# A change to a kernel

A Trainium2 kernel in raw Bass. Each change is traced through the code before it is run; then its result is given, and at the end why.

## The inputs

From the reference program:

~~~python
kernel_name = 'mk_recurrent_d1_jaxref_r8_b58ba0'
_drawn_inputs = setup_inputs
def setup_inputs(seed: int=0):
    np.random.seed(seed)
    _w = jnp.asarray
    def _L0_attn_setup():
        import jax, jax.numpy as jnp
        import numpy as np
        EMBED_DIM = 256
        NUM_HEADS = 32
        HEAD_DIM = EMBED_DIM // NUM_HEADS
        BATCH = 2
        SEQ_LEN = 256
        key = jax.random.key(seed)
        ks = jax.random.split(key, 5)
        scale = 1.0 / np.sqrt(EMBED_DIM)
        x = jax.random.normal(ks[0], (BATCH, SEQ_LEN, EMBED_DIM), dtype=jnp.float32)
        Wq = jax.random.normal(ks[1], (EMBED_DIM, EMBED_DIM), dtype=jnp.float32) * scale
        Wk = jax.random.normal(ks[2], (EMBED_DIM, EMBED_DIM), dtype=jnp.float32) * scale
        Wv = jax.random.normal(ks[3], (EMBED_DIM, EMBED_DIM), dtype=jnp.float32) * scale
        Wo = jax.random.normal(ks[4], (EMBED_DIM, EMBED_DIM), dtype=jnp.float32) * scale
        return {'x': x, 'Wq': Wq, 'Wk': Wk, 'Wv': Wv, 'Wo': Wo}
    _L0_attn_in = _L0_attn_setup()
    def _L0_ffn_setup():
        import jax, jax.numpy as jnp
        import numpy as np
        N_GROUP = 8
        TOPK_GROUP = 3
        TOP_K = 6
        ROUTED_SCALE = 1.0
        key = jax.random.key(seed)
        ks = jax.random.split(key, 8)
        B, S, H, I, E = (2, 256, 256, 128, 32)
        SI = 2 * I
        s = 0.02
        return {'hidden_states': jax.random.normal(ks[0], (B, S, H), jnp.float32), 'gate_weight': jax.random.normal(ks[1], (E, H), jnp.float32) * s, 'w1': jax.random.normal(ks[2], (E, I, H), jnp.float32) * s, 'w2': jax.random.normal(ks[3], (E, H, I), jnp.float32) * s, 'w3': jax.random.normal(ks[4], (E, I, H), jnp.float32) * s, 'sw1': jax.random.normal(ks[5], (SI, H), jnp.float32) * s, 'sw2': jax.random.normal(ks[6], (H, SI), jnp.float32) * s, 'sw3': jax.random.normal(ks[7], (SI, H), jnp.float32) * s}
    _L0_ffn_in = _L0_ffn_setup()
    _d = {'L0_attn_x': _L0_attn_in['x'], 'L0_attn_Wq': _L0_attn_in['Wq'], 'L0_attn_Wk': _L0_attn_in['Wk'], 'L0_attn_Wv': _L0_attn_in['Wv'], 'L0_attn_Wo': _L0_attn_in['Wo'], 'L0_ffn_gate_weight': _L0_ffn_in['gate_weight'], 'L0_ffn_w1': _L0_ffn_in['w1'], 'L0_ffn_w2': _L0_ffn_in['w2'], 'L0_ffn_w3': _L0_ffn_in['w3'], 'L0_ffn_sw1': _L0_ffn_in['sw1'], 'L0_ffn_sw2': _L0_ffn_in['sw2'], 'L0_ffn_sw3': _L0_ffn_in['sw3']}
    _x0 = _d['L0_attn_x']
    _d['L0_attn_x'] = jax.random.normal(jax.random.fold_in(jax.random.key(seed), 1), (8, 512, 256), dtype=_x0.dtype)
    del _x0
    return _d
def setup_inputs(seed=0):
    import zlib
    import numpy as np
    out = dict(_drawn_inputs(seed))
    spreads = {}
    factors = {'L0_attn_Wq': 7.196,
     'L0_attn_Wk': 7.267,
     'L0_attn_Wv': 7.167,
     'L0_attn_Wo': 7.189,
     'L0_ffn_gate_weight': 8.0,
     'L0_ffn_w1': 8.0,
     'L0_ffn_w2': 8.0,
     'L0_ffn_w3': 8.0,
     'L0_ffn_sw1': 7.606,
     'L0_ffn_sw2': 7.551,
     'L0_ffn_sw3': 7.53}
    for name, (base, spread) in spreads.items():
        noise = np.random.default_rng([zlib.crc32(name.encode()), seed]).standard_normal(out[name].shape)
        drawn = base * np.exp(spread * noise) if base else spread * noise
        out[name] = jnp.asarray(drawn.astype(out[name].dtype))
    for name, factor in factors.items():
        out[name] = (out[name] * factor).astype(out[name].dtype)
    return out
~~~

## The kernel

This version passes the check below. Parts that the changes do not touch are left out, as marked.

~~~python
from contextlib import ExitStack
import numpy as np
import concourse.bass as bass
from concourse import mybir
ALU = mybir.AluOpType
ACT = mybir.ActivationFunctionType
F32 = mybir.dt.float32
BF16 = mybir.dt.bfloat16
F16 = mybir.dt.float16
I32 = mybir.dt.int32
I16 = mybir.dt.int16
AX_X = mybir.AxisListType.X
P = 128
B, S, H = 8, 512, 256
T = B * S
TILES = T // P
TB = S // P
HC = H // P
E, I, SI = 32, 128, 256
GROUPS, TOP_GROUPS, TOP_K = 8, 3, 6
PER_GROUP = E // GROUPS
HEAD_DIM = 8
SCALE = 1.0 / float(np.sqrt(HEAD_DIM))
EPS = 1e-5
XN_RING = 3
BATCH_ROWS = TB * TOP_K
WEXP = HC * 2 * I + H
PART = 256
EB = E // B
HALF = EB // 2
X_UP, W_UP = 256.0, 64.0
PARTS = ((0, 0), (0, 1), (1, 0))
SHARED = ((0, 0), (1, 0), (0, 1))
SLOT_TILES = T * TOP_K // P + E
PAIRS, DEEP = SLOT_TILES // 2, 6
RING = 2 * DEEP
FIELDS, FIELD = 6, 5
WORDS = -(-SLOT_TILES // FIELDS)
GATHERS = TILES * TOP_K
GATHER_PAIRS = GATHERS // 2
GATH_RING = 16
BEHIND = 4 * DEEP + 2
SLOTS = SLOT_TILES * P
FIRST_PAGES = tuple(-(-((t + 1) * TOP_K + E - 1) // 4) * 4 for t in range(TB))
WARM = 28
# ... lines 46 to 49 left out
def in_steps(*stages):
    for s in range(min(-lead for _, lead, _ in stages), max(n - lead for _, lead, n in stages)):
        for stage, lead, n in stages:
            if 0 <= s + lead < n:
                stage(s + lead)
def gated_attention_moe(nc, x, wq, wk_, wvT, wo, gwT, wexp, sw13T, sw2T, out):
    with ExitStack() as ctx:
        def sb(name, shape, dt=F32):
            return ctx.enter_context(nc.sbuf_tensor(name, shape, dt))
        def sem(name):
            return ctx.enter_context(nc.semaphore(name))
        def sems(name, n):
            return [sem(f"{name}{i}") for i in range(n)]
        slots_d = nc.dram_tensor("slots_d", [SLOTS, H], F32).ap()
        ysh_d = nc.dram_tensor("ysh_d", [T, H], F32).ap()
        table_d = nc.dram_tensor("table_d", [2 * WORDS], I16).ap()
        x_b, ysh_b = (a.rearrange("(b t p) c -> b p t c", t=TB, p=P) for a in (x, ysh_d))
        x_t, ysh_t, out_t = (a.rearrange("(t p) c -> t p c", p=P) for a in (x, ysh_d, out))
# ... lines 68 to 70 left out
        early = sb("early", [P, 9632])
        def carve(n, dt=F32):
            places["at"] += n
            v = early[:, places["at"] - n:places["at"]]
            return v if dt == F32 else v.bitcast(dt)
        def chunks(v, c=HC):
            return v.rearrange("p (c n) -> p c n", c=c)
        xn = [chunks(carve(TB * H), TB) for _ in range(XN_RING)]
        xnT = [chunks(carve(HC * S)) for _ in range(2)]
        w_q, w_k, w_vT, w_o, sw2 = (chunks(carve(HC * H)) for _ in range(5))
        raw_at = (2 * TB * H, 2 * HC * S + XN_RING * TB * H + 5 * HC * H)
        raw_last = [early[:, at:at + HALF * WEXP].rearrange("p (e c) -> p e c", e=HALF) for at in raw_at]
        sw13_raw = w_all[:, (E - 2) * WEXP:(E - 2) * WEXP + 2 * HC * SI]
        sw13 = sb("sw13", [P, 2, 2, HC, SI], F16)
# ... lines 85 to 87 left out
        ident = sb("ident", [P, P])
        tri = sb("tri", [P, P], BF16)
        ones = sb("ones", [P, P], BF16)
        work = sb("work", [P, 9 * 512 + 1024])
        def part(at, n, c=None):
            return chunks(work[:, at:at + n], c) if c else work[:, at:at + n]
        g_s, a_s, p_s, r_s, m_s = (part(512 * k, 512, HC) for k in range(5))
        silu_s = [part(2560 + 512 * k, 512) for k in range(2)]
        hT_s = part(3584, 1024, HC)
        y_s = part(4608, 1024, TB)
        mx, nmx, rsum, rinv = (sb(n, [P, HC]) for n in ("mx", "nmx", "rsum", "rinv"))
        slot = part(0, RING * H, RING)
        at = RING * H
        xT = [part(at + 2 * H * k, 2 * H).bitcast(F16).rearrange("p (s h c n) -> p s h c n", s=2, h=2, c=HC)
              for k in range(2)]
        at += 4 * H
        silu_e, h_e = ([part(at + (2 * n + k) * 2 * I, 2 * I, 2) for k in range(2)] for n in range(2))
        at += 8 * I
        hT_e = [part(at + 2 * P * k, 2 * P).bitcast(F16).rearrange("p (s h n) -> p s h n", s=2, h=2) for k in range(2)]
        at += 4 * P
        assert at <= work.shape[1]
        gath = early[:, 0:GATH_RING * H].rearrange("p (k c) -> p k c", k=GATH_RING)
        at = raw_at[0] + HALF * WEXP
        w_packed = early[0:1, at:at + WORDS]
        assert at + WORDS <= GATH_RING * H <= XN_RING * TB * H + HC * S
        at = XN_RING * TB * H + HC * S
        y_e = early[:, at:at + RING * H].rearrange("p (k c) -> p k c", k=DEEP)
        at += RING * H
        x_l, ysh_l, g_l, o_l = ([early[:, at + (2 * n + k) * H:at + (2 * n + k + 1) * H] for k in range(2)] for n in range(4))
# ... lines 117 to 141 left out
        at = places["at"] - BATCH_ROWS * E - 5 * gfull - 7 * full
# ... lines 143 to 155 left out
        ps = ctx.enter_context(nc.psum_tensor("ps", [P, 8, 512], F32))
# ... lines 157 to 170 left out
        s_xn = sem("s_xn")
# ... lines 172 to 190 left out
        s_zero = sem("s_zero")
        s_first_pads = sems("s_first_pads", TB)
        s_pads = sems("s_pads", B)
        s_disp = sems("s_disp", XN_RING)
        s_g_ps, s_a_ps, s_s_ps, s_r_ps, s_m_ps = (sem(f"s_{n}_ps") for n in "gasrm")
        s_g, s_a, s_p, s_r, s_m = (sem(f"s_{n}") for n in "gaprm")
        s_ab_ps = sem("s_ab_ps")
# ... lines 198 to 206 left out
        s_ri = sem("s_ri")
        s_ysh = sems("s_ysh", 2)
        s_slot = sems("s_slot", DEEP)
        s_eT_ps, s_eab_ps, s_ehT_ps, s_ey_ps = (sem(n) for n in ("s_eT_ps", "s_eab_ps", "s_ehT_ps", "s_ey_ps"))
        s_eThi, s_eT, s_esilu, s_eh = (sem(n) for n in ("s_eThi", "s_eT", "s_esilu", "s_eh"))
        s_ehThi, s_ehT, s_ey = (sem(n) for n in ("s_ehThi", "s_ehT", "s_ey"))
        s_store = sems("s_store", DEEP)
        s_gath = sems("s_gath", GATH_RING)
        s_xl, s_yshl, s_out = (sems(n, 2) for n in ("s_xl", "s_yshl", "s_out"))
        s_acc, s_gate, s_sg, s_o = (sem(n) for n in ("s_acc", "s_gate", "s_sg", "s_o"))
        def turned_half(v, n):
            return v[:, :, 2 * n * P:(2 * n + 2) * P]
        def turned_psum(n):
            return chunks(ps[:, 2 + n, :])
        def count_bank(b):
            return 2 if b == 0 else 5
# ... lines 223 to 225 left out
        def raw_weights(b):
            return w_all[:, (b + 1) * (EB * WEXP):(b + 2) * (EB * WEXP)].rearrange("p (e c) -> p e c", e=EB)
        def rank_of(at):
            return at - at % TOP_K + TOP_K - 1 - at % TOP_K
        def up(p):
            return ps[:, 2 + p % 2, :].rearrange("p (h w n) -> p h w n", h=2, w=2)
        def rows_of(b):
            return s_all[:, b * TB * H:(b + 1) * TB * H]
        block = ctx.enter_context(nc.Block())
        ENG = mybir.EngineType
        @block.sync
        def _(sp):
            def load_x(b):
                sp.dma_start(rows_of(b).rearrange("p (t c) -> p t c", c=H), x_b[b]).then_inc(s_x[b], 16)
# ... lines 240 to 262 left out
                             pad[:].unsqueeze(1).to_broadcast([P, to - at, H])).then_inc(s_pads[b], 16)
                at = to
            sp.wait_ge(s_h, (B - 1) * HC + 1)
            sp.wait_ge(s_disp[2], 16 * BATCH_ROWS * 2)
            sp.wait_ge(s_at, 2 * (B - 1))
            for k in range(2):
                at = ((B - 1) * EB + k * HALF) * WEXP
# ... lines 270 to 272 left out
            with nc.allow_non_contiguous_dma(reason="a small table"):
                sp.dma_start(table_d.unsqueeze(1), table[0:2 * WORDS, :]).then_inc(s_table_d, 16)
            sp.wait_ge(s_table_d, 16)
            sp.dma_start(w_packed.bitcast(I16), table_d.unsqueeze(0)).then_inc(s_tables, 16)
            sp.wait_ge(s_tables, 16)
            for k, n in enumerate((3, 3, 2)):
                sp.wait_ge(s_disp[k], 16 * BATCH_ROWS * n)
            sp.wait_ge(s_at, 2 * B)
            for k in range(2):
                sp.wait_ge(s_ysh[k], 16 * (B // 2))
            sp.wait_ge(s_wlo, B * EB)
            def rows_of_pair(p):
                return slots_d[p * (2 * P):(p + 1) * (2 * P), :].rearrange("(h p) c -> p h c", p=P)
            def load_slots(p):
                k = p % DEEP
                if p >= DEEP:
                    sp.wait_ge(s_eT_ps, p - DEEP + 1)
                sp.dma_start(slot[:, 2 * k:2 * k + 2, :], rows_of_pair(p)).then_inc(s_slot[k], 16)
            def store_y(p):
                sp.wait_ge(s_ey, p + 1)
                sp.dma_start(rows_of_pair(p), y_e[:, p % DEEP, :].rearrange("p (h c) -> p h c", h=2)).then_inc(
                    s_store[p % DEEP], 16)
            def load_shared(q):
# ... lines 296 to 316 left out
        def _(pool):
            pool.memset(ident[:], 0.0).then_inc(s_const, 1)
            pool.memset(pad[:], 0.0).then_inc(s_const, 1)
            pool.memset(tri[:], 1.0).then_inc(s_const, 1)
            pool.memset(ones[:], 1.0).then_inc(s_const, 1)
            for r in (restart, restart4, restart8):
                pool.memset(r[:], 1.0).then_inc(s_const, 1)
            pool.iota(tile_i[:], pattern=[[P, 3]], base=0, channel_multiplier=3 * P).then_inc(s_const, 1)
            pool.wait_ge(s_const, 8)
            pool.affine_select(out=ident[:], in_=ident[:], compare_op=ALU.not_equal, fill=1.0,
                               base=0, pattern=[[-1, P]], channel_multiplier=1).then_inc(s_const, 1)
            pool.affine_select(out=tri[:], in_=tri[:], compare_op=ALU.is_gt, fill=0.0,
                               base=0, pattern=[[1, P]], channel_multiplier=-1).then_inc(s_const, 1)
            for r, n in ((restart, E), (restart4, TB), (restart8, GROUPS)):
                pool.memset(r[:].rearrange("p (t e) -> p t e", e=n)[:, :, 0:1], 0.0).then_inc(s_const, 1)
            def let_pass(b, n):
                nxt = b + 1 < B
                due = {4: (s_s_ps, b + 1), 8: (s_y_ps, 2 * b + 1), 10: (s_r_ps, b + 1), 12: (s_y_ps, 2 * b + 2),
                       14: (s_m_ps, b + 1), 18: (s_at_ps, 2 * b + 2)}
                if nxt:
                    due.update({2: (s_xt_ps, 2 * b + 4), 6: (s_lg_ps, b + 2), 16: (s_cnt, b + 2),
                                20: (s_ab_ps, HC * b + HC + 1), 22: (s_a_ps, b + 2)})
                if b == 0:
                    n -= 4
                if n in due:
                    pool.wait_ge(*due[n])
            for b in range(B):
                pool.wait_ge(s_xn, b * TB + TB)
                pool.wait_ge(s_slots, b + 1)
                if b >= 1:
                    pool.wait_ge(s_pads[b], 16)
                for t in range(TB):
                    if b == 0:
                        pool.wait_ge(s_first_pads[t], 16)
                    for k in range(TOP_K):
                        at = b * BATCH_ROWS + t * TOP_K + k
                        let_pass(b, t * TOP_K + k)
                        pool.indirect_dma_start(slots_d[:, :], bass.IndirectOffsetOnAxis(ap=slot_at[:, at:at + 1], axis=0),
                                                xn[b % XN_RING][:, t, :], None).then_inc(s_disp[b % XN_RING], 16)
            stored = 0
            for at in range(GATHERS):
                pages = at + E
                complete = min(-(-pages // 2), PAIRS)
                for pair in range(stored, complete):
                    pool.wait_ge(s_store[pair % DEEP], 16 * (pair // DEEP + 1))
                stored = complete
                if at >= GATH_RING:
                    pool.wait_ge(s_acc, at - GATH_RING + 1)
                ahead = at // 2 + 20
                if at % 2 == 0:
                    pool.wait_ge(s_eab_ps, min(ahead + 1, PAIRS))
                else:
                    pool.wait_ge(s_ehT_ps, min(ahead, PAIRS))
                pool.indirect_dma_start(gath[:, at % GATH_RING, :], None, slots_d[:, :],
                                        bass.IndirectOffsetOnAxis(ap=slot_at[:, rank_of(at):rank_of(at) + 1], axis=0),
                                        bounds_check=SLOTS - 1, oob_is_err=False).then_inc(s_gath[at % GATH_RING], 16)
        @block.scalar
        def _(act):
            act.dma_start(g_w[:], gwT.rearrange("(c p) n -> p c n", p=P)).then_inc(s_gw, 16)
            def root(b):
                act.wait_ge(s_var, b + 1)
                act.activation(std[:], var[:], ACT.Sqrt).then_inc(s_std, 1)
            def normal(b, n):
                act.wait_ge(s_rstd, b)
                if b >= XN_RING:
                    act.wait_ge(s_disp[b % XN_RING], 16 * BATCH_ROWS * (b // XN_RING))
                    act.wait_ge(s_g_ps, (b - XN_RING + 1) * HC)
                for t in (2 * n, 2 * n + 1):
                    act.activation(xn[b % XN_RING][:, t, :], rows_of(b)[:, t * H:(t + 1) * H], ACT.Identity,
                                   bias=shift[:, t:t + 1], scale=rstd[:, t:t + 1]).then_inc(s_xn, 1)
            def weights_of_rows(b):
                act.wait_ge(s_ri, b + 1)
                for c in range(HC):
                    act.activation(p_s[:, c, :], p_s[:, c, :], ACT.Copy, scale=rinv[:, c:c + 1]).then_inc(s_p, 1)
            def turned(b):
                for n in range(2):
                    act.wait_ge(s_xt_ps, b * 2 + n + 1)
                    act.activation(turned_half(xnT[b % 2], n), turned_psum(n), ACT.Copy).then_inc(s_xt, 1)
            def gate_scores(b):
                act.wait_ge(s_lg_ps, b + 1)
                if b >= 1:
                    act.wait_ge(s_shift, b)
                act.activation(logits, ps[:, 4, 0:full], ACT.Copy).then_inc(s_lg, 1)
                for n in range(2):
                    act.activation(turned_half(xnT16[:, 0], n), turned_psum(n), ACT.Copy, scale=X_UP).then_inc(s_xthi, 1)
                act.wait_ge(s_shift, b + 1)
                act.activation(expd, shifted, ACT.Exp).then_inc(s_exp, 1)
                if b + 1 < B:
                    root(b + 1)
# ... lines 406 to 410 left out
            def high_weights_last():
                act.wait_ge(s_wlast, 32)
                act.wait_ge(s_wlo, (B - 1) * EB)
                for k in range(2):
                    act.activation(weights_of(B - 1, 0)[:, k * HALF:(k + 1) * HALF], raw_last[k], ACT.Copy,
                                   scale=W_UP).then_inc(s_whi, 1)
            def gram(b):
                act.wait_ge(s_g_ps, b * HC + HC)
                act.activation(g_s, chunks(ps[:, 0, :]), ACT.Copy).then_inc(s_g, 1)
            def batch(b):
                last = b == B - 1
                if not last:
                    act.dma_start(w_all[:, (b + 1) * (EB * WEXP):(b + 2) * (EB * WEXP)],
                                  wexp[:, b * (EB * WEXP):(b + 1) * (EB * WEXP)]).then_inc(s_wexp, 16)
                act.wait_ge(s_a_ps, b + 1)
                act.activation(a_s, chunks(ps[:, 1, :]), ACT.Copy).then_inc(s_a, 1)
                for m in range(HC):
                    act.wait_ge(s_ab_ps, b * HC + m + 1)
                    act.activation(silu_s[m], ps[:, 4 + 2 * m, :], ACT.Silu, scale=1.0 / (X_UP * W_UP)).then_inc(s_silu, 1)
                if not last:
                    turned(b + 1)
                act.wait_ge(s_nmx, b + 1)
                for c in range(HC):
                    act.activation(p_s[:, c, :], ps[:, 0, c * H:(c + 1) * H], ACT.Exp, bias=nmx[:, c:c + 1],
                                   scale=SCALE, accum_out=rsum[:, c:c + 1]).then_inc(s_ex, 1)
                if not last:
                    gate_scores(b + 1)
                weights_of_rows(b)
                if last:
                    high_weights_last()
                for n in range(2):
                    if n == 0 and b == 0:
                        for t in range(TB):
                            act.wait_ge(s_first_pads[t], 16)
                    elif n == 0:
                        act.wait_ge(s_ysh[(b - 1) % 2], 16 * ((b - 1) // 2) + 16)
                    act.wait_ge(s_y_ps, b * 2 + n + 1)
                    act.activation(y_s[:, 2 * n:2 * n + 2, :],
                                   ps[:, 6 + n, :].rearrange("p (t c) -> p t c", c=H), ACT.Copy).then_inc(s_y, 1)
                    if n == 0:
                        act.wait_ge(s_r_ps, b + 1)
                        act.activation(r_s, chunks(ps[:, 1, :]), ACT.Copy).then_inc(s_r, 1)
                act.wait_ge(s_y, b * 2 + 2)
                act.dma_start(ysh_b[b], y_s).then_inc(s_ysh[b % 2], 16)
                if b + 2 < B:
                    normal(b + 2, 0)
                act.wait_ge(s_m_ps, b + 1)
                act.activation(m_s, chunks(ps[:, 1, :]), ACT.Copy).then_inc(s_m, 1)
                if b + 2 < B:
                    normal(b + 2, 1)
                if not last:
                    gram(b + 1)
                for n in range(2):
                    act.wait_ge(s_at_ps, b * 2 + n + 1)
                    act.activation(rows_of(b)[:, n * 2 * H:(n + 1) * 2 * H], ps[:, 2 + n, :], ACT.Copy).then_inc(s_at, 1)
                if not last:
                    high_weights(b)
# ... lines 468 to 470 left out
            root(0)
            act.wait_ge(s_sw_raw, 16)
            act.activation(sw13[:, 0].rearrange("p w c n -> p (w c n)"), sw13_raw, ACT.Copy, scale=W_UP).then_inc(s_swhi, 1)
            turned(0)
            act.activation(nmx[:, 0:1], pad[:, 0:1], ACT.Exp).then_inc(s_warm, 1)
            gate_scores(0)
            gram(0)
            for n in range(2):
                normal(1, n)
            for b in range(B):
                batch(b)
            def high_rows(p):
                if p >= 2:
                    act.wait_ge(s_eab_ps, p - 1)
                act.wait_ge(s_eT_ps, p + 1)
                act.activation(xT[p % 2][:, 0].rearrange("p h c n -> p (h c n)"), ps[:, 0, :], ACT.Copy,
                               scale=X_UP).then_inc(s_eThi, 1)
            def silu(p):
                if p >= 2:
                    act.wait_ge(s_eh, p - 1)
                act.wait_ge(s_eab_ps, p + 1)
                act.activation(silu_e[p % 2], up(p)[:, :, 0, :], ACT.Silu,
                               scale=1.0 / (X_UP * W_UP)).then_inc(s_esilu, 1)
            def gate(q):
                if q % 3 == 2:
                    t = q // 3
# ... lines 497 to 500 left out
            def turned_hidden(p):
                if p >= 2:
                    act.wait_ge(s_ey_ps, p - 1)
                act.wait_ge(s_ehT_ps, p + 1)
                act.activation(hT_e[p % 2][:, 0].rearrange("p h n -> p (h n)"), ps[:, 4 + p % 2, 0:2 * P],
                               ACT.Copy).then_inc(s_ehThi, 1)
            def evict(p):
                if p >= DEEP:
                    act.wait_ge(s_store[p % DEEP], p // DEEP * 16)
                act.wait_ge(s_ey_ps, p + 1)
                act.activation(y_e[:, p % DEEP, :], ps[:, 6 + p % 2, :], ACT.Copy).then_inc(s_ey, 1)
            in_steps((high_rows, 2, PAIRS), (silu, 1, PAIRS), (gate, -BEHIND, GATHER_PAIRS), (turned_hidden, 0, PAIRS),
                     (evict, -1, PAIRS))
        @block.tensor
        def _(pe):
            pe.wait_ge(s_const, 13)
            def turn(b):
                for n in range(2):
                    pe.wait_ge(s_xn, b * TB + 2 * n + 2)
                    if n == 0 and b >= 2:
                        pe.wait_ge(s_at, b * 2 - 2)
# ... lines 522 to 564 left out
            def gram(b, m):
                for t in range(TB):
                    mm = pe.matmul(ps[:, 0, m * H:(m + 1) * H], xn[b % XN_RING][:, t, m * P:(m + 1) * P],
                                   xn[b % XN_RING][:, t, :], start=(t == 0), stop=(t == TB - 1))
                mm.then_inc(s_g_ps, 1)
            def batch(b):
                last = b == B - 1
                pe.wait_ge(s_lg, b + 1)
                if b >= 1:
                    pe.wait_ge(s_pos, b + 1)
                pe.wait_ge(s_xtlo, b * 2 + 2)
                shared_up(0)
                if b == 0:
                    count(b)
                pe.wait_ge(s_g, b + 1)
                if b >= 1:
                    pe.wait_ge(s_m, b)
                product(1, g_s, w_k, s_a_ps)
                if b >= 1:
                    pe.wait_ge(s_y, b * 2)
                shared_up(1)
                if not last:
                    turn(b + 1)
                pe.wait_ge(s_a, b + 1)
                product(0, w_q, a_s, s_s_ps)
                if not last:
                    gate(b + 1)
                pe.wait_ge(s_h, b * HC + HC)
                half_by_tile(0, 6, hT_s, sw2, s_y_ps)
                pe.wait_ge(s_p, b * HC + HC)
                product(1, p_s, w_o, s_r_ps)
                half_by_tile(1, 6, hT_s, sw2, s_y_ps)
                pe.wait_ge(s_r, b + 1)
                product(1, w_vT, r_s, s_m_ps)
                if not last:
                    gram(b + 1, 0)
                    gram(b + 1, 1)
                    count(b + 1)
                pe.wait_ge(s_m, b + 1)
                if not last:
                    pe.wait_ge(s_xtlo, b * 2 + 4)
                else:
                    pe.wait_ge(s_at, b * 2)
                for n in range(2):
                    half_by_tile(n, 2, xnT[b % 2], m_s, s_at_ps)
# ... lines 610 to 626 left out
            def weights_at(tile):
                word, n = packed[tile // FIELDS], tile % FIELDS
                return ((word >> (16 * (n // 3) + FIELD * (n % 3))) & (E - 1)) * (2 * WEXP)
            def turn_rows(p):
                if p >= 1:
                    pe.wait_ge(s_eT, p)
                pe.wait_ge(s_slot[p % DEEP], p // DEEP * 16 + 16)
                for h in range(2):
                    for c in range(HC):
                        mm = pe.transpose(ps[:, 0, (h * HC + c) * P:(h * HC + c + 1) * P],
                                          slot[:, 2 * (p % DEEP) + h, c * P:(c + 1) * P], ident[:])
                mm.then_inc(s_eT_ps, 1)
            def hidden(p):
                pe.wait_ge(s_eT, p + 1)
                if p >= 2:
                    pe.wait_ge(s_eh, p - 1)
                for h in range(2):
                    at = weights_at(2 * p + h)
                    for k in range(HC):
                        for n, (x_low, w_low) in enumerate(SHARED):
                            mm = pe.matmul(ps[:, 2 + p % 2, h * 2 * I:(h + 1) * 2 * I], xT[p % 2][:, x_low, h, k, :],
                                           w16[:, bass.ds(at + (w_low * WEXP + k * 2 * I), 2 * I)],
                                           start=(n == 0 and k == 0), stop=(n == 2 and k == HC - 1))
                mm.then_inc(s_eab_ps, 1)
            def turn_hidden(p):
                pe.wait_ge(s_eh, p + 1)
                if p >= 2:
                    pe.wait_ge(s_ehT, p - 1)
# ... lines 655 to 657 left out
            def expert_out(p):
# ... lines 659 to 661 left out
                for h in range(2):
                    at = weights_at(2 * p + h)
                    for n, (h_low, w_low) in enumerate(SHARED):
                        mm = pe.matmul(ps[:, 6 + p % 2, h * H:(h + 1) * H], hT_e[p % 2][:, h_low, h, :],
                                       w16[:, bass.ds(at + (w_low * WEXP + HC * 2 * I), H)],
                                       start=(n == 0), stop=(n == 2))
                mm.then_inc(s_ey_ps, 1)
            in_steps((turn_hidden, 0, PAIRS), (expert_out, -1, PAIRS), (turn_rows, 3, PAIRS), (hidden, 2, PAIRS))
        @block.vector
        def _(dve):
            links = {"n": 0}
            def then(ins):
                links["n"] += 1
                ins.then_inc(s_chain, 1)
                dve.wait_ge(s_chain, links["n"])
            def spread_of(b):
# ... lines 678 to 687 left out
            def spread_root(b):
                dve.wait_ge(s_std, b + 1)
                then(dve.reciprocal(rough[:], std[:]))
                then(dve.tensor_tensor(newt[:], rough[:], rough[:], ALU.mult))
                then(dve.tensor_tensor(newt[:], newt[:], var[:], ALU.mult))
                then(dve.tensor_scalar(newt[:], newt[:], -0.5, 1.5, ALU.mult, ALU.add))
                then(dve.tensor_tensor(rstd[:], rough[:], newt[:], ALU.mult))
            def normal(b):
                for t in range(TB):
                    dve.tensor_scalar(xn[b][:, t, :], rows_of(b)[:, t * H:(t + 1) * H],
                                      mv[:, t, 0:1], rstd[:, t:t + 1], ALU.subtract, ALU.mult).then_inc(s_xn, 1)
            def moved_mean():
                dve.scalar_tensor_tensor(shift[:], mv[:, :, 0], -1.0, rstd[:], ALU.mult, ALU.mult).then_inc(s_rstd, 1)
            def by(v, n):
                return v.rearrange("p (t e) -> p t e", e=n)
            def spread(v, n):
                return v.unsqueeze(2).to_broadcast([P, v.shape[1], n])
            def every_tile(v):
                return v.unsqueeze(1).to_broadcast([P, TB, E])
# ... lines 707 to 718 left out
            def route(b):
                dve.wait_ge(s_lg, b + 1)
                then(dve.tensor_reduce(row1[:], by(logits, E), AX_X, ALU.max))
                dve.tensor_tensor(by(shifted, E), by(logits, E), spread(row1[:], E), ALU.subtract).then_inc(s_shift, 1)
                for n in range(2):
                    dve.wait_ge(s_xthi, b * 2 + n + 1)
                    dve.scalar_tensor_tensor(turned_half(xnT16[:, 1], n), turned_psum(n), X_UP, turned_half(xnT16[:, 0], n),
                                             ALU.mult, ALU.subtract).then_inc(s_xtlo, 1)
                dve.wait_ge(s_exp, b + 1)
                then(dve.tensor_reduce(row2[:], by(expd, E), AX_X, ALU.add))
                then(dve.reciprocal(row3[:], row2[:]))
                then(dve.tensor_tensor(by(scores, E), by(expd, E), spread(row3[:], E), ALU.mult))
                then(dve.tensor_reduce(gs, scores.rearrange("p (n g) -> p n g", g=PER_GROUP), AX_X, ALU.max))
                choose(gs, GROUPS, TOP_GROUPS, ggt, geq, gpref, gsel, restart8[:])
                then(dve.tensor_tensor(masked.rearrange("p (n g) -> p n g", g=PER_GROUP),
                                       scores.rearrange("p (n g) -> p n g", g=PER_GROUP),
                                       gsel.unsqueeze(2).to_broadcast([P, gfull, PER_GROUP]), ALU.mult))
                choose(masked, E, TOP_K, gt, eq, pref, sel, restart[:])
                dve.tensor_copy(sel16[:], sel).then_inc(s_sel, 1)
            def place(b):
                def by_expert(v):
                    return v.rearrange("p (e t) -> p e t", t=TB)
                def by_tile(v):
                    return v.rearrange("p (e t) -> p t e", t=TB)
# ... lines 743 to 779 left out
                then(ins)
                dve.tensor_scalar(slot_at[:, b * BATCH_ROWS:(b + 1) * BATCH_ROWS].rearrange("p (t k) -> p t k", k=TOP_K),
                                  top8[:, :, 0:TOP_K], -1.0, None, ALU.add).then_inc(s_slots, 1)
            def weigh(b):
                to = wk[:, b * BATCH_ROWS:(b + 1) * BATCH_ROWS]
                ranked = by_rank.rearrange("p (t k e) -> p t k e", t=TB, k=TOP_K)
                def every_rank(v):
                    return by(v, E).unsqueeze(2).to_broadcast([P, TB, TOP_K, E])
                for t in range(0, TB, 2):
                    dve.tensor_tensor(ranked[:, t:t + 2], every_rank(pos)[:, t:t + 2],
                                      top8[:, t:t + 2, 0:TOP_K].unsqueeze(3).to_broadcast([P, 2, TOP_K, E]), ALU.is_equal)
                then(dve.tensor_tensor(wts, masked, sel, ALU.mult))
                dve.tensor_reduce(row1[:], by(wts, E), AX_X, ALU.add)
                dve.tensor_tensor(ranked[:, 0:2], ranked[:, 0:2], every_rank(wts)[:, 0:2], ALU.mult)
                then(dve.tensor_tensor(ranked[:, 2:4], ranked[:, 2:4], every_rank(wts)[:, 2:4], ALU.mult))
                then(dve.tensor_scalar(row2[:], row1[:], 1e-20, W_UP, ALU.add, ALU.mult))
                dve.reciprocal(row3[:], row2[:])
                then(dve.tensor_reduce(to, by(by_rank, E), AX_X, ALU.add))
                then(dve.tensor_tensor(by(to, TOP_K), by(to, TOP_K), spread(row3[:], TOP_K), ALU.mult))
# ... lines 799 to 812 left out
            def hidden(b, m):
                dve.wait_ge(s_silu, b * HC + m + 1)
                dve.scalar_tensor_tensor(hT_s[:, m, :], ps[:, 5 + 2 * m, :], 1.0 / (X_UP * W_UP), silu_s[m],
                                         ALU.mult, ALU.mult).then_inc(s_h, 1)
# ... lines 817 to 822 left out
            def low_weights(b):
                dve.wait_ge(s_whi, b + 1)
                for e in range(EB):
                    low_part(weights_of(b, 1)[:, e], raw_weights(b)[:, e], weights_of(b, 0)[:, e])
            def low_weights_last():
                for k in range(2):
                    dve.wait_ge(s_whi, B + k)
                    for e in range(HALF):
                        low_part(weights_of(B - 1, 1)[:, k * HALF + e], raw_last[k][:, e],
                                 weights_of(B - 1, 0)[:, k * HALF + e])
            def batch(b):
                hidden(b, 0)
                hidden(b, 1)
                dve.wait_ge(s_s_ps, b + 1)
                dve.tensor_reduce(mx[:], chunks(ps[:, 0, :]), AX_X, ALU.max).then_inc(s_mx, 1)
                dve.wait_ge(s_mx, b + 1)
                dve.tensor_scalar(nmx[:], mx[:], -SCALE, None, ALU.mult).then_inc(s_nmx, 1)
                if b == 0:
                    weigh(0)
                if b + 2 < B:
                    spread_of(b + 2)
                dve.wait_ge(s_ex, b * HC + HC)
                dve.reciprocal(rinv[:], rsum[:]).then_inc(s_ri, 1)
                if b == B - 1:
                    low_weights(b - 1)
                    page_table()
                    low_weights_last()
                    return
                route(b + 1)
                if b >= 1:
                    low_weights(b - 1)
                if b + 2 < B:
                    spread_root(b + 2)
                    moved_mean()
                place(b + 1)
                weigh(b + 1)
            dve.memset(y_s, 0.0).then_inc(s_zero, 1)
            spread_of(0)
            spread_root(0)
            normal(0)
            dve.wait_ge(s_swhi, 1)
            dve.scalar_tensor_tensor(sw13[:, 1].rearrange("p w c n -> p (w c n)"), sw13_raw, W_UP,
                                     sw13[:, 0].rearrange("p w c n -> p (w c n)"), ALU.mult, ALU.subtract).then_inc(s_swlo, 1)
            spread_of(1)
            dve.wait_ge(s_const, 13)
# ... lines 868 to 870 left out
                dve.memset(v[:, :, 0:1], 0.0)
            dve.memset(steps[:, 0:1], 0.0)
            route(0)
            spread_root(1)
            moved_mean()
            place(0)
            for b in range(B):
                batch(b)
            def sums(q):
                t, k = q // 3, q // 3 % 2
                if q % 3 == 0:
# ... lines 882 to 892 left out
            def finish(t):
                k = t % 2
                dve.wait_ge(s_gate, t + 1)
                dve.tensor_tensor(g_l[k], g_l[k], s_all[:, t * H:(t + 1) * H], ALU.mult).then_inc(s_sg, 1)
                dve.wait_ge(s_sg, t + 1)
                dve.wait_ge(s_xl[k], 16 * (t // 2) + 16)
                if t >= 2:
                    dve.wait_ge(s_out[k], 16 * (t // 2))
                dve.tensor_tensor(o_l[k], g_l[k], x_l[k], ALU.add).then_inc(s_o, 1)
            def low_rows(p):
                dve.wait_ge(s_eThi, p + 1)
                dve.scalar_tensor_tensor(xT[p % 2][:, 1].rearrange("p h c n -> p (h c n)"), ps[:, 0, :], X_UP,
                                         xT[p % 2][:, 0].rearrange("p h c n -> p (h c n)"),
                                         ALU.mult, ALU.subtract).then_inc(s_eT, 1)
            def hidden_rows(p):
                dve.wait_ge(s_esilu, p + 1)
                if p >= 2:
                    dve.wait_ge(s_ehT_ps, p - 1)
                dve.scalar_tensor_tensor(h_e[p % 2], up(p)[:, :, 1, :], 1.0 / (X_UP * W_UP),
                                         silu_e[p % 2], ALU.mult, ALU.mult).then_inc(s_eh, 1)
            def low_hidden(p):
                dve.wait_ge(s_ehThi, p + 1)
                dve.tensor_tensor(hT_e[p % 2][:, 1].rearrange("p h n -> p (h n)"), ps[:, 4 + p % 2, 0:2 * P],
                                  hT_e[p % 2][:, 0].rearrange("p h n -> p (h n)"), ALU.subtract).then_inc(s_ehT, 1)
            in_steps((sums, -BEHIND, GATHER_PAIRS), (low_rows, 2, PAIRS), (hidden_rows, 1, PAIRS), (low_hidden, 0, PAIRS))
            finish(TILES - 1)
def kernel(L0_attn_x, L0_attn_Wq, L0_attn_Wk, L0_attn_Wv, L0_attn_Wo, L0_ffn_gate_weight, L0_ffn_w1, L0_ffn_w2,
           L0_ffn_w3, L0_ffn_sw1, L0_ffn_sw2, L0_ffn_sw3):
    import concourse.bacc as bacc
    from concourse.bass_utils import run_bass_kernel_spmd as run
    def lay(a):
        return np.ascontiguousarray(a)
    a = {
        "x": lay(np.asarray(L0_attn_x).reshape(T, H)),
        "wq": lay(np.asarray(L0_attn_Wq)),
        "wk": lay(np.asarray(L0_attn_Wk)),
        "wvT": lay(np.asarray(L0_attn_Wv).T),
        "wo": lay(np.asarray(L0_attn_Wo)),
        "gwT": lay(np.asarray(L0_ffn_gate_weight).T),
    }
    w13 = np.stack([np.asarray(L0_ffn_w1), np.asarray(L0_ffn_w3)])
    w13 = w13.reshape(2, E, I, HC, P).transpose(4, 1, 3, 0, 2).reshape(P, E, HC * 2 * I)
    w2 = np.asarray(L0_ffn_w2).transpose(2, 0, 1)
    a["wexp"] = lay(np.concatenate([w13, w2], axis=2).reshape(P, E * WEXP))
    a["sw13T"] = lay(np.stack([np.asarray(L0_ffn_sw1).T, np.asarray(L0_ffn_sw3).T]))
    a["sw2T"] = lay(np.asarray(L0_ffn_sw2).T)
    nc = bacc.Bacc("TRN2", target_bir_lowering=False, num_devices=1)
    aps = [nc.dram_tensor(f"in_{n}", v.shape, mybir.dt.from_np(v.dtype), kind="ExternalInput").ap() for n, v in a.items()]
    out = nc.dram_tensor("out", (T, H), F32, kind="ExternalOutput").ap()
    gated_attention_moe(nc, *aps, out)
    r = run(nc, [{f"in_{n}": v for n, v in a.items()}], core_ids=[0])
    return r.results[0]["out"].reshape(B, S, H)
~~~

## The check

Each version is built for the chip and then run in the instruction-level simulator with its race detector on. The run must end, and the outputs must be finite and agree with the reference within bounds. A version can fail by a data race, a semaphore race, a deadlock, NaN or inf, wrong values, a read of memory that it has not written, or a refusal by the build. The simulator fills memory that was never written with NaN and refuses most reads of bytes that still belong to an earlier tile.

## Change 1, to the kernel above

~~~diff
--- before.py
+++ after.py
@@ -22,7 +22,7 @@
 HEAD_DIM = 8
 SCALE = 1.0 / float(np.sqrt(HEAD_DIM))
 EPS = 1e-5
-XN_RING = 3
+XN_RING = 2
 BATCH_ROWS = TB * TOP_K
 WEXP = HC * 2 * I + H
 PART = 256
@@ -61,6 +61,7 @@
         def sems(name, n):
             return [sem(f"{name}{i}") for i in range(n)]
         slots_d = nc.dram_tensor("slots_d", [SLOTS, H], F32).ap()
+        slots16_d = slots_d.bitcast(F16)
         ysh_d = nc.dram_tensor("ysh_d", [T, H], F32).ap()
         table_d = nc.dram_tensor("table_d", [2 * WORDS], I16).ap()
         x_b, ysh_b = (a.rearrange("(b t p) c -> b p t c", t=TB, p=P) for a in (x, ysh_d))
@@ -75,10 +76,11 @@
             return v if dt == F32 else v.bitcast(dt)
         def chunks(v, c=HC):
             return v.rearrange("p (c n) -> p c n", c=c)
-        xn = [chunks(carve(TB * H), TB) for _ in range(XN_RING)]
+        split_0 = carve(TB * H)
+        xn = [chunks(carve(TB * H), TB) for _ in range(XN_RING)][::-1]
         xnT = [chunks(carve(HC * S)) for _ in range(2)]
         w_q, w_k, w_vT, w_o, sw2 = (chunks(carve(HC * H)) for _ in range(5))
-        raw_at = (2 * TB * H, 2 * HC * S + XN_RING * TB * H + 5 * HC * H)
+        raw_at = (XN_RING * TB * H, 2 * HC * S + (1 + XN_RING) * TB * H + 5 * HC * H)
         raw_last = [early[:, at:at + HALF * WEXP].rearrange("p (e c) -> p e c", e=HALF) for at in raw_at]
         sw13_raw = w_all[:, (E - 2) * WEXP:(E - 2) * WEXP + 2 * HC * SI]
         sw13 = sb("sw13", [P, 2, 2, HC, SI], F16)
@@ -91,16 +93,16 @@
         work = sb("work", [P, 9 * 512 + 1024])
         def part(at, n, c=None):
             return chunks(work[:, at:at + n], c) if c else work[:, at:at + n]
-        g_s, a_s, p_s, r_s, m_s = (part(512 * k, 512, HC) for k in range(5))
-        silu_s = [part(2560 + 512 * k, 512) for k in range(2)]
-        hT_s = part(3584, 1024, HC)
-        y_s = part(4608, 1024, TB)
+        g_s, a_s, p_s = (part(512 * k, 512, HC) for k in range(3))
+        r_s, m_s = a_s, p_s
+        silu_s = [part(1536 + 512 * k, 512) for k in range(2)]
+        hT_s = part(2560, 1024, HC)
+        y_s = part(3584, 1024, TB)
+        split = [v.rearrange("p (t c) -> p t c", t=TB) for v in (split_0, part(4608, 1024))]
+        split16 = [v.bitcast(F16).rearrange("p (t s c) -> p t s c", t=TB, s=2) for v in (split_0, part(4608, 1024))]
         mx, nmx, rsum, rinv = (sb(n, [P, HC]) for n in ("mx", "nmx", "rsum", "rinv"))
-        slot = part(0, RING * H, RING)
+        xT = part(0, RING * H).bitcast(F16).rearrange("p (k c n) -> p k c n", k=DEEP, c=2 * HC)
         at = RING * H
-        xT = [part(at + 2 * H * k, 2 * H).bitcast(F16).rearrange("p (s h c n) -> p s h c n", s=2, h=2, c=HC)
-              for k in range(2)]
-        at += 4 * H
         silu_e, h_e = ([part(at + (2 * n + k) * 2 * I, 2 * I, 2) for k in range(2)] for n in range(2))
         at += 8 * I
         hT_e = [part(at + 2 * P * k, 2 * P).bitcast(F16).rearrange("p (s h n) -> p s h n", s=2, h=2) for k in range(2)]
@@ -109,8 +111,8 @@
         gath = early[:, 0:GATH_RING * H].rearrange("p (k c) -> p k c", k=GATH_RING)
         at = raw_at[0] + HALF * WEXP
         w_packed = early[0:1, at:at + WORDS]
-        assert at + WORDS <= GATH_RING * H <= XN_RING * TB * H + HC * S
-        at = XN_RING * TB * H + HC * S
+        assert at + WORDS <= GATH_RING * H <= (1 + XN_RING) * TB * H + HC * S
+        at = (1 + XN_RING) * TB * H + HC * S
         y_e = early[:, at:at + RING * H].rearrange("p (k c) -> p k c", k=DEEP)
         at += RING * H
         x_l, ysh_l, g_l, o_l = ([early[:, at + (2 * n + k) * H:at + (2 * n + k + 1) * H] for k in range(2)] for n in range(4))
@@ -191,6 +193,7 @@
         s_zero = sem("s_zero")
         s_first_pads = sems("s_first_pads", TB)
         s_pads = sems("s_pads", B)
+        s_split_hi, s_split = sem("s_split_hi"), sem("s_split")
         s_disp = sems("s_disp", XN_RING)
         s_g_ps, s_a_ps, s_s_ps, s_r_ps, s_m_ps = (sem(f"s_{n}_ps") for n in "gasrm")
         s_g, s_a, s_p, s_r, s_m = (sem(f"s_{n}") for n in "gaprm")
@@ -207,8 +210,8 @@
         s_ri = sem("s_ri")
         s_ysh = sems("s_ysh", 2)
         s_slot = sems("s_slot", DEEP)
-        s_eT_ps, s_eab_ps, s_ehT_ps, s_ey_ps = (sem(n) for n in ("s_eT_ps", "s_eab_ps", "s_ehT_ps", "s_ey_ps"))
-        s_eThi, s_eT, s_esilu, s_eh = (sem(n) for n in ("s_eThi", "s_eT", "s_esilu", "s_eh"))
+        s_eab_ps, s_ehT_ps, s_ey_ps = (sem(n) for n in ("s_eab_ps", "s_ehT_ps", "s_ey_ps"))
+        s_esilu, s_eh = (sem(n) for n in ("s_esilu", "s_eh"))
         s_ehThi, s_ehT, s_ey = (sem(n) for n in ("s_ehThi", "s_ehT", "s_ey"))
         s_store = sems("s_store", DEEP)
         s_gath = sems("s_gath", GATH_RING)
@@ -263,7 +266,8 @@
                              pad[:].unsqueeze(1).to_broadcast([P, to - at, H])).then_inc(s_pads[b], 16)
                 at = to
             sp.wait_ge(s_h, (B - 1) * HC + 1)
-            sp.wait_ge(s_disp[2], 16 * BATCH_ROWS * 2)
+            sp.wait_ge(s_split, B - 1)
+            sp.wait_ge(s_g_ps, (B - 1) * HC)
             sp.wait_ge(s_at, 2 * (B - 1))
             for k in range(2):
                 at = ((B - 1) * EB + k * HALF) * WEXP
@@ -275,8 +279,8 @@
             sp.wait_ge(s_table_d, 16)
             sp.dma_start(w_packed.bitcast(I16), table_d.unsqueeze(0)).then_inc(s_tables, 16)
             sp.wait_ge(s_tables, 16)
-            for k, n in enumerate((3, 3, 2)):
-                sp.wait_ge(s_disp[k], 16 * BATCH_ROWS * n)
+            for k in range(XN_RING):
+                sp.wait_ge(s_disp[k], 16 * BATCH_ROWS * (B // XN_RING))
             sp.wait_ge(s_at, 2 * B)
             for k in range(2):
                 sp.wait_ge(s_ysh[k], 16 * (B // 2))
@@ -286,8 +290,8 @@
             def load_slots(p):
                 k = p % DEEP
                 if p >= DEEP:
-                    sp.wait_ge(s_eT_ps, p - DEEP + 1)
-                sp.dma_start(slot[:, 2 * k:2 * k + 2, :], rows_of_pair(p)).then_inc(s_slot[k], 16)
+                    sp.wait_ge(s_eab_ps, p - DEEP + 1)
+                sp.dma_start_transpose(xT[:, k], slots16_d[p * (2 * P):(p + 1) * (2 * P), :]).then_inc(s_slot[k], 16)
             def store_y(p):
                 sp.wait_ge(s_ey, p + 1)
                 sp.dma_start(rows_of_pair(p), y_e[:, p % DEEP, :].rearrange("p (h c) -> p h c", h=2)).then_inc(
@@ -341,7 +345,7 @@
                 if n in due:
                     pool.wait_ge(*due[n])
             for b in range(B):
-                pool.wait_ge(s_xn, b * TB + TB)
+                pool.wait_ge(s_split, b + 1)
                 pool.wait_ge(s_slots, b + 1)
                 if b >= 1:
                     pool.wait_ge(s_pads[b], 16)
@@ -352,7 +356,7 @@
                         at = b * BATCH_ROWS + t * TOP_K + k
                         let_pass(b, t * TOP_K + k)
                         pool.indirect_dma_start(slots_d[:, :], bass.IndirectOffsetOnAxis(ap=slot_at[:, at:at + 1], axis=0),
-                                                xn[b % XN_RING][:, t, :], None).then_inc(s_disp[b % XN_RING], 16)
+                                                split[b % XN_RING][:, t, :], None).then_inc(s_disp[b % XN_RING], 16)
             stored = 0
             for at in range(GATHERS):
                 pages = at + E
@@ -379,7 +383,7 @@
             def normal(b, n):
                 act.wait_ge(s_rstd, b)
                 if b >= XN_RING:
-                    act.wait_ge(s_disp[b % XN_RING], 16 * BATCH_ROWS * (b // XN_RING))
+                    act.wait_ge(s_split, b - XN_RING + 1)
                     act.wait_ge(s_g_ps, (b - XN_RING + 1) * HC)
                 for t in (2 * n, 2 * n + 1):
                     act.activation(xn[b % XN_RING][:, t, :], rows_of(b)[:, t * H:(t + 1) * H], ACT.Identity,
@@ -388,6 +392,11 @@
                 act.wait_ge(s_ri, b + 1)
                 for c in range(HC):
                     act.activation(p_s[:, c, :], p_s[:, c, :], ACT.Copy, scale=rinv[:, c:c + 1]).then_inc(s_p, 1)
+            def split_high(b):
+                act.wait_ge(s_xn, b * TB + TB)
+                if b >= XN_RING:
+                    act.wait_ge(s_disp[b % XN_RING], 16 * BATCH_ROWS * (b // XN_RING))
+                act.activation(split16[b % XN_RING][:, :, 0, :], xn[b % XN_RING], ACT.Copy, scale=X_UP).then_inc(s_split_hi, 1)
             def turned(b):
                 for n in range(2):
                     act.wait_ge(s_xt_ps, b * 2 + n + 1)
@@ -436,6 +445,8 @@
                 if not last:
                     gate_scores(b + 1)
                 weights_of_rows(b)
+                if not last:
+                    split_high(b + 1)
                 if last:
                     high_weights_last()
                 for n in range(2):
@@ -471,6 +482,7 @@
             root(0)
             act.wait_ge(s_sw_raw, 16)
             act.activation(sw13[:, 0].rearrange("p w c n -> p (w c n)"), sw13_raw, ACT.Copy, scale=W_UP).then_inc(s_swhi, 1)
+            split_high(0)
             turned(0)
             act.activation(nmx[:, 0:1], pad[:, 0:1], ACT.Exp).then_inc(s_warm, 1)
             gate_scores(0)
@@ -479,12 +491,6 @@
                 normal(1, n)
             for b in range(B):
                 batch(b)
-            def high_rows(p):
-                if p >= 2:
-                    act.wait_ge(s_eab_ps, p - 1)
-                act.wait_ge(s_eT_ps, p + 1)
-                act.activation(xT[p % 2][:, 0].rearrange("p h c n -> p (h c n)"), ps[:, 0, :], ACT.Copy,
-                               scale=X_UP).then_inc(s_eThi, 1)
             def silu(p):
                 if p >= 2:
                     act.wait_ge(s_eh, p - 1)
@@ -509,7 +515,7 @@
                     act.wait_ge(s_store[p % DEEP], p // DEEP * 16)
                 act.wait_ge(s_ey_ps, p + 1)
                 act.activation(y_e[:, p % DEEP, :], ps[:, 6 + p % 2, :], ACT.Copy).then_inc(s_ey, 1)
-            in_steps((high_rows, 2, PAIRS), (silu, 1, PAIRS), (gate, -BEHIND, GATHER_PAIRS), (turned_hidden, 0, PAIRS),
+            in_steps((silu, 1, PAIRS), (gate, -BEHIND, GATHER_PAIRS), (turned_hidden, 0, PAIRS),
                      (evict, -1, PAIRS))
         @block.tensor
         def _(pe):
@@ -627,24 +633,15 @@
             def weights_at(tile):
                 word, n = packed[tile // FIELDS], tile % FIELDS
                 return ((word >> (16 * (n // 3) + FIELD * (n % 3))) & (E - 1)) * (2 * WEXP)
-            def turn_rows(p):
-                if p >= 1:
-                    pe.wait_ge(s_eT, p)
+            def hidden(p):
                 pe.wait_ge(s_slot[p % DEEP], p // DEEP * 16 + 16)
-                for h in range(2):
-                    for c in range(HC):
-                        mm = pe.transpose(ps[:, 0, (h * HC + c) * P:(h * HC + c + 1) * P],
-                                          slot[:, 2 * (p % DEEP) + h, c * P:(c + 1) * P], ident[:])
-                mm.then_inc(s_eT_ps, 1)
-            def hidden(p):
-                pe.wait_ge(s_eT, p + 1)
                 if p >= 2:
                     pe.wait_ge(s_eh, p - 1)
                 for h in range(2):
                     at = weights_at(2 * p + h)
                     for k in range(HC):
                         for n, (x_low, w_low) in enumerate(SHARED):
-                            mm = pe.matmul(ps[:, 2 + p % 2, h * 2 * I:(h + 1) * 2 * I], xT[p % 2][:, x_low, h, k, :],
+                            mm = pe.matmul(ps[:, 2 + p % 2, h * 2 * I:(h + 1) * 2 * I], xT[:, p % DEEP, x_low * HC + k, h * P:(h + 1) * P],
                                            w16[:, bass.ds(at + (w_low * WEXP + k * 2 * I), 2 * I)],
                                            start=(n == 0 and k == 0), stop=(n == 2 and k == HC - 1))
                 mm.then_inc(s_eab_ps, 1)
@@ -666,7 +663,7 @@
                                        w16[:, bass.ds(at + (w_low * WEXP + HC * 2 * I), H)],
                                        start=(n == 0), stop=(n == 2))
                 mm.then_inc(s_ey_ps, 1)
-            in_steps((turn_hidden, 0, PAIRS), (expert_out, -1, PAIRS), (turn_rows, 3, PAIRS), (hidden, 2, PAIRS))
+            in_steps((turn_hidden, 0, PAIRS), (expert_out, -1, PAIRS), (hidden, 2, PAIRS))
         @block.vector
         def _(dve):
             links = {"n": 0}
@@ -780,6 +777,12 @@
                 then(ins)
                 dve.tensor_scalar(slot_at[:, b * BATCH_ROWS:(b + 1) * BATCH_ROWS].rearrange("p (t k) -> p t k", k=TOP_K),
                                   top8[:, :, 0:TOP_K], -1.0, None, ALU.add).then_inc(s_slots, 1)
+            def split_low(b):
+                dve.wait_ge(s_split_hi, b + 1)
+                for t in range(TB):
+                    ins = dve.scalar_tensor_tensor(split16[b % XN_RING][:, t, 1, :], xn[b % XN_RING][:, t], X_UP,
+                                                   split16[b % XN_RING][:, t, 0, :], ALU.mult, ALU.subtract)
+                ins.then_inc(s_split, 1)
             def weigh(b):
                 to = wk[:, b * BATCH_ROWS:(b + 1) * BATCH_ROWS]
                 ranked = by_rank.rearrange("p (t k e) -> p t k e", t=TB, k=TOP_K)
@@ -849,6 +852,7 @@
                     low_weights_last()
                     return
                 route(b + 1)
+                split_low(b + 1)
                 if b >= 1:
                     low_weights(b - 1)
                 if b + 2 < B:
@@ -899,11 +903,6 @@
                 if t >= 2:
                     dve.wait_ge(s_out[k], 16 * (t // 2))
                 dve.tensor_tensor(o_l[k], g_l[k], x_l[k], ALU.add).then_inc(s_o, 1)
-            def low_rows(p):
-                dve.wait_ge(s_eThi, p + 1)
-                dve.scalar_tensor_tensor(xT[p % 2][:, 1].rearrange("p h c n -> p (h c n)"), ps[:, 0, :], X_UP,
-                                         xT[p % 2][:, 0].rearrange("p h c n -> p (h c n)"),
-                                         ALU.mult, ALU.subtract).then_inc(s_eT, 1)
             def hidden_rows(p):
                 dve.wait_ge(s_esilu, p + 1)
                 if p >= 2:
@@ -914,7 +913,7 @@
                 dve.wait_ge(s_ehThi, p + 1)
                 dve.tensor_tensor(hT_e[p % 2][:, 1].rearrange("p h n -> p (h n)"), ps[:, 4 + p % 2, 0:2 * P],
                                   hT_e[p % 2][:, 0].rearrange("p h n -> p (h n)"), ALU.subtract).then_inc(s_ehT, 1)
-            in_steps((sums, -BEHIND, GATHER_PAIRS), (low_rows, 2, PAIRS), (hidden_rows, 1, PAIRS), (low_hidden, 0, PAIRS))
+            in_steps((sums, -BEHIND, GATHER_PAIRS), (hidden_rows, 1, PAIRS), (low_hidden, 0, PAIRS))
             finish(TILES - 1)
 def kernel(L0_attn_x, L0_attn_Wq, L0_attn_Wk, L0_attn_Wv, L0_attn_Wo, L0_ffn_gate_weight, L0_ffn_w1, L0_ffn_w2,
            L0_ffn_w3, L0_ffn_sw1, L0_ffn_sw2, L0_ffn_sw3):
~~~

### Trace

1. The hunks in order.
 - `XN_RING` 3 to 2. `slots16_d` is an F16 view of `slots_d`.
 - `split_0` is carved first, then two `xn` in reverse order; `raw_at` follows.
 - `work` is laid out again: `r_s = a_s`, `m_s = p_s`, `silu_s`, `hT_s` and `y_s` move down, `split[1]` sits at 4608. `xT` becomes a six-deep F16 ring at 0 and `slot` goes.
 - `w_packed` assert and `y_e` offset use `(1 + XN_RING)`.
 - Semaphores: `s_split_hi`, `s_split` added; `s_eT_ps`, `s_eThi`, `s_eT` removed.
 - SP: waits on `s_split`, `s_g_ps` and `s_disp` change; `load_slots` transposes by DMA.
 - Pool: waits `s_split`, scatters `split`.
 - ACT: `normal` waits `s_split`; `split_high` added, `high_rows` removed.
 - PE: `turn_rows` removed, `hidden` waits `s_slot`.
 - DVE: `split_low` added, one call in `batch`; `low_rows` removed.

2. Space and offsets in `early`. The carve is 1024 + 2 x 1024 words, the same 3072 as three `xn` before. `split_0` is 0..1024, `xn[1]` 1024..2048, `xn[0]` 2048..3072, `xnT[0]` 3072..4096. `raw_at` is (2048, 2048 + 3072 + 2560 = 7680), both as before. `w_packed` is at 3584 with 38 words, ending at 3622 <= 4096 <= 4096. The sizes close.

3. Does `raw_last[0]` (2048..3584) overwrite live data? Batch 7 uses `xn[1]`, so `xn[0]` last holds batch 6. Its readers are `turn(6)`, `gram(6)` and the split of 6. `sp.wait_ge(s_g_ps, (B - 1) * HC)` is 14, the end of `gram(6)`, and matmuls complete in program order by the Trainium skill's TensorE page. `s_at >= 14` covers `xnT[0]`. The split of 6 is to be covered by `s_split >= 7`; the count is taken up in step 7.

4. Aliases in `work`. `r_s` is written after `s_r_ps = b + 1`, and PE read `a_s` for `s_s_ps` earlier. `a_s` is next written after `s_a_ps = b + 2`, behind the product reading `r_s`. `m_s` is written after `s_m_ps = b + 1`, behind the product reading `p_s`; the next `p_s` write is behind ACT's own wait on `s_at_ps = 2b + 2`, the last `m_s` read. Both close. `y_s` is 3584..4608, and `split[1]` 4608..5632 is disjoint from it.

5. Expert phase. `xT` has 3072 words = 6144 F16 = 6 x 4 x 256. One load takes 256 rows by 512 F16 columns into `[128, 4, 256]`. A row holds 256 high then 256 low values, so chunk `x_low * HC + k` matches `hidden`. Reuse: load 6 waits `s_eab_ps >= 1`, after `hidden(0)`. `hidden(6)` waits `s_slot[0] >= 32`. The X-bar operand is 2-byte, goes to SBUF, and is issued from SP alone, so only one transposing stream exists. `silu_e` 3072..3584, `h_e` up to 4096 and `hT_e` up to 4608 cover old `hT_s` and `y_s`; SP waited `s_at` and both `s_ysh` before any load, and everything there descends from a load. The exact destination convention of `dma_start_transpose` is something the Trainium skill does not say. The driver of SP's loop is in left-out lines.

6. Who writes the split buffers? The high half is `split16[...][:, :, 0, :]` by ACT. Calls: `split_high(0)` before `turned(0)`, then `split_high(b + 1)` for b = 0..6. That is eight batches, `s_split_hi` reaching 8. `split_high(2)` waits `s_disp[0] >= 384`, the 24 scatters of batch 0.

7. The low half is `split16[...][:, t, 1, :]` by DVE, only in `split_low`. Its only printed call is `split_low(b + 1)` after `route(b + 1)` in `batch`. For b = 0..6 this makes batches 1..7; `batch(7)` returns before it. The prologue reads `route(0)`, `spread_root(1)`, `moved_mean()`, `place(0)`, then the loop. Could a left-out line hold `split_low(0)`? The name is new in this change, and the line offset between the hunks at 849 (+3) and 899 (+4) is used up by the one added line. No line is added in the prologue, so `split_low(0)` is never issued.

8. Effect on batch 0. Pool executes `pool.wait_ge(s_split, b + 1)`, that is `s_split >= 1`. The first increment comes from `split_low(1)` inside `batch(0)`. Is it reachable? It waits `s_split_hi >= 2`, from `split_high(1)`, which waits `s_xn >= 8` and, with b = 1 < 2, no dispatch. `normal(2, 0)` on ACT waits `s_split >= 1` and stands behind `split_high(1)`, so nothing blocks. `split_low(1)` writes `split16[1]` at 4608, not `split_0`. Pool then passes and scatters `split[0][:, t, :]`, 256 words a row. Words 0..127 are the high values; words 128..255 are the low half of `split_0`.

9. Has anything else written `split_0`'s low halves by then? `xn` starts at 1024. `gath` covers 0..4096 but comes after all scatters. No printed line writes the low halves in words 0..1024 earlier; those cells hold the simulator's NaN fill. The first scatter of batch 0 reads never-written memory.

10. Effect later. `s_split` after `split_low(k)` is k. Pool for batch 6 waits 7 and gets it from `split_low(7)`. Pool for batch 7 waits 8; the maximum is 7, so it would never pass, and SP's wait for `s_disp[1] >= 1536` would stay unmet. SP's `s_split >= 7` from step 3 is met by `split_low(7)`, which follows `split_low(6)`. `normal(3)` waits 2, which comes from `split_low(2)` in the same batch; no earlier block arises.

11. Two faults share the missing `split_low(0)`. The read of unwritten words comes with Pool's first scatter of batch 0, on every schedule. The hang on `s_split >= 8` is equally certain but only at batch 7, and would show first only if a DMA source were not checked. Since no slot row is loaded into the expert phase before the hang, NaN would not reach an output. The forecast is a read of never-written memory, with the deadlock as the second candidate.

Verdict before the run: it reads memory that it has not written, or goes out of bounds (chance of passing: 2 in 100).

### Result

The version read memory that it had not written, or went out of bounds.

~~~text
RuntimeError: Attempt to read data for sbuf tensor early (id: 8) accessed memory that's partially uninitialized
~~~

## Trying a fix

Steps 7 to 9 found this: no `split_low(0)` is issued, so batch 0's scatter reads words 128..255 of each `split_0` row, unwritten bytes of the message's tensor `early`. Step 10's shortfall of `s_split` is the same omission. One prologue call, after `route(0)`, supplies both.

~~~diff
--- before.py
+++ after.py
@@ -876,4 +876,5 @@
             dve.memset(steps[:, 0:1], 0.0)
             route(0)
+            split_low(0)
             spread_root(1)
             moved_mean()
~~~

The call writes all four low halves and makes `s_split` equal b + 1 after batch b, so Pool's last wait for 8 is met. `split_high(0)` comes before `turned(0)` and `gate_scores(0)`, which `route(0)` needs, so no wait cycle appears. The counts of `normal` and SP then cover the intended splits. The main remaining risk is the first execution of the DMA transpose, its layout and the left-out SP loop. Chance of passing: 81 in 100.

The patched version passed the check.

The run confirms that the added call closes the fault and the wait for 8, and that the transposing loads give values within bounds; the patched version was not run on a chip. The patch cures the fault and keeps the whole change. DVE now waits for `s_split_hi` before `spread_root(1)`. By the printed waits the call could likewise stand after `moved_mean()`, ahead of `place(0)`; that placing was not run.

## Why change 1 failed

The rule is the check's own: for a scatter's source, as here, memory that the program has not written may not be read. Before the change Pool waited on `s_xn` and scattered `xn`, whose rows `normal(0)` had written whole.

By the code a chip would be harmed too (not run): it would scatter stale low halves for batch 0, then Pool would wait for an eighth increment that never comes.

The trace in hindsight. The forecast before the run was right. Steps 7 to 9 decided it and hold, and the line-offset count of step 7 (+3, then +4, with one added line) recounts correctly. Step 9 spoke for printed lines only, and the message bears it out. Step 5 left the destination layout of `dma_start_transpose` open; the patched version settles it for the simulator only. The hang of step 10 was never reached by a run.

To carry over. When a per-batch stage is added to a software pipeline as `stage(b + 1)` inside the loop, check that the prologue issues `stage(0)` on every engine that has a half of it. Count the semaphore's increments against its last wait, because a later batch's increment can release the first batch's reader.
